# A change to a kernel

A Trainium2 kernel in raw Bass. Each change is traced through the code before it is run; then its result is given, and at the end why.

## The inputs

From the reference program:

~~~python
kernel_name = 'mk_hybrid_d1_jaxref_r8_f259c6'
~~~

The reference program's inputs, by name, type and shape:

~~~text
L0_attn_a_x: float32 [16, 256, 128]
L0_attn_a_head_dim_mask: int32 [128]
L0_attn_a_w_q: float32 [128, 128]
L0_attn_a_w_k: float32 [128, 128]
L0_attn_a_w_v: float32 [128, 128]
L0_attn_a_w_o: float32 [128, 128]
L0_attn_b_attn_W: float32 [128, 384]
L0_attn_b_attn_b: float32 [384]
L0_attn_b_out_W: float32 [128, 128]
L0_attn_b_out_b: float32 [128]
L0_ffn_router_w: float32 [128, 8]
L0_ffn_w1: float32 [8, 128, 512]
L0_ffn_b1: float32 [8, 512]
L0_ffn_w2: float32 [8, 512, 128]
L0_ffn_b2: float32 [8, 128]
L0_ffn_sw1: float32 [128, 512]
L0_ffn_sb1: float32 [512]
L0_ffn_sw2: float32 [512, 128]
L0_ffn_sb2: float32 [128]
~~~

## The kernel

This version passes the check below. Parts that the changes do not touch are left out, as marked.

~~~python
import math
from contextlib import ExitStack
import concourse.bass as bass
from concourse import mybir
ALU = mybir.AluOpType
ACT = mybir.ActivationFunctionType
AX = mybir.AxisListType
F32 = mybir.dt.float32
BF16 = mybir.dt.bfloat16
F32R = mybir.dt.float32r
I32 = mybir.dt.int32
U32 = mybir.dt.uint32
P = 128
SEQS, SEQ, D = 16, 256, 128
T = SEQS * SEQ
NT = T // P
PAIRS = SEQS // 2
E, F = 8, 512
FT = F // P
CAP = min(max(4, math.ceil(2 * 1.25 * T / E)), T)
CH = 2
CHUNKS = CAP // P // CH
NCH = E * CHUNKS
PIECES = T // (CH * P)
FRONT = (10, 9)
ITEMS = PIECES + NCH
SLOT_TILES = E * CHUNKS * CH
RING = 5
ROWS = 10
XR = 136
FAR = 65536.0
# ... lines 32 to 38 stand in the diff
LAYERS = 2
WB_LOADS = 11
LEAD, SECOND, PLACED = 5, 8, 5
LIMITS, GATES = 7, 14
START = 3
DISPATCHED = 7
def need(eng, sem, value):
    if value > 0:
        eng.wait_ge(sem, value)
def piece_of(l, w):
    if w < FRONT[l]:
        return w
    return w - NCH if w >= FRONT[l] + NCH else None
def item_of_chunk(l, c):
    return ITEMS * l + FRONT[l] + c
def item_of_piece(l, p):
    return ITEMS * l + (p if p < FRONT[l] else p + NCH)
def valid(pair):
    return 0 <= pair < PAIRS
def shifted_group(i, h, g, by):
    q = GRP * h + g + by
    return i + q // (2 * GRP), q // GRP % 2, q % GRP
class Signals:
    pass
def build(nc, x_in, hd_mask, w_q, w_k, w_v, w_o, attn_W, attn_b, out_W, out_b, router_w,
          w1, b1, w2, b2, sw1, sb1, sw2, sb2, out):
    with ExitStack() as ctx:
        def sb(name, shape, dt=F32):
            return ctx.enter_context(nc.sbuf_tensor(name, shape, dt))
        def sem(name):
            return ctx.enter_context(nc.semaphore(name))
# ... lines 70 to 75 stand in the diff
        ones_bf = sb("ones_bf", [P, P], BF16)
        rev = sb("rev", [P, E])
        neg_half = sb("neg_half", [P, 4])
        base_row = sb("base_row", [P, 32], BF16)
        first_slot = sb("first_slot", [P, E]); end_slot = sb("end_slot", [P, E])
        slot_id = sb("slot_id", [P, SLOT_TILES])
        wq = sb("wq", [P, D]); wk = sb("wk", [P, D]); wv = sb("wv", [P, D]); wo = sb("wo", [P, D])
        mask_i = sb("mask_i", [P, 1], I32); mask_f = sb("mask_f", [P, 1])
        wT = sb("wT", [P, 3, D])
        wo_m = sb("wo_m", [P, D])
        m_qk = sb("m_qk", [P, D])
        m_vo = sb("m_vo", [P, D])
        router = sb("router", [P, E])
        sw1_s = sb("sw1_s", [P, F]); sw2_s = sb("sw2_s", [P, FT, D])
        bias_rows = sb("bias_rows", [38, P]); bias_T = sb("bias_T", [P, 38])
        b2_b = sb("b2_b", [P, E, D]); sb2_b = sb("sb2_b", [P, D])
        x = sb("x", [P, NT, D])
        xnT_all = sb("xnT_all", [P, T])
        xr = sb("xr", [P, NT, XR])
# ... lines 95 to 98 left out
        xnT = sb("xnT", [P, 2, SEQ]); v_s = sb("v_s", [P, 2, 2, D])
# ... lines 100 to 111 left out
        bdk = sb("bdk", [P, 2, GRP, 4, SEQ], F32R)
        with ExitStack() as shared_place:
            xg = shared_place.enter_context(nc.sbuf_tensor("xg", [P, RING, CH, XR], F32))
            yo = shared_place.enter_context(nc.sbuf_tensor("yo", [P, RING, CH, D], F32))
        pt = sb("pt", [P, 2, 3, 512])
        qc = sb("qc", [P, 2, GRP, SEQ], F32R)
        qk32 = sb("qk32", [P, 2, SEQ])
        with ExitStack() as shared_place:
            probs = shared_place.enter_context(nc.sbuf_tensor("probs", [P, 2, 2, SEQ], F32))
            pT = shared_place.enter_context(nc.sbuf_tensor("pT", [P, 2, SEQ], F32))
            gT = shared_place.enter_context(nc.sbuf_tensor("gT", [P, SEQ], F32))
        qks = sb("qks", [P, 2, 2, 2, SEQ], F32R)
        oT = sb("oT", [P, GRP, SEQ])
        on = sb("on", [P, 2, HEADS, HD]); onT = sb("onT", [P, SEQ]); osum = sb("osum", [P, 2, HEADS])
        xT_hl = sb("xT_hl", [P, 2, 2, CH * P], F32R)
        sw1_hl = sb("sw1_hl", [P, 2, F], F32R)
        w1_hl = [sb(f"w1_hl{k}", [P, 2, F], F32R) for k in range(2)]
        hT = sb("hT", [P, 2, FT, CH * P])
        w1_s = [sb(f"w1_s{k}", [P, F]) for k in range(2)]
        w2_s = [sb(f"w2_s{k}", [P, FT, D]) for k in range(2)]
        row_cur = sb("row_cur", [P, ROWS, CH], U32)
# ... lines 133 to 139 stand in the diff
        S.const_pool = sem("const_pool")
        S.const_dve = sem("const_dve")
        S.x_head = sem("x_head")
        S.x_second = sem("x_second")
        S.x_tail = sem("x_tail")
        S.w_in = sem("w_in")
        S.w_moe_in = sem("w_moe_in")
        S.bias_in = sem("bias_in")
        S.bias_tr = sem("bias_tr")
        S.bias_set = sem("bias_set")
        S.w_tr = sem("w_tr")
        S.w_trs = sem("w_trs")
        S.wfold_mm = sem("wfold_mm")
        S.wfold = sem("wfold")
        S.zero_set = sem("zero_set")
# ... lines 155 to 161 stand in the diff
        S.ln_rstd = sem("ln_rstd")
        S.xn_ready = sem("xn_ready")
        S.xn_tr = sem("xn_tr")
        S.xnT_ready = sem("xnT_ready")
        S.gv_done = sem("gv_done")
        S.gT_ready = sem("gT_ready")
        S.v_ready = sem("v_ready")
        S.scores_done = sem("scores_done")
        S.max_ready = sem("max_ready")
        S.probs_ready = sem("probs_ready")
        S.probs_tr = sem("probs_tr")
        S.pT_ready = sem("pT_ready")
        S.y_done = sem("y_done")
        S.rsum_ready = sem("rsum_ready")
        S.attn_added = sem("attn_added")
        S.ln2_stats = sem("ln2_stats")
        S.ln2_mv = sem("ln2_mv")
        S.ln2_ve = sem("ln2_ve")
        S.ln2_rstd = sem("ln2_rstd")
        S.ln_nb = sem("ln_nb")
        S.ln2_nb = sem("ln2_nb")
        S.ln_nm = sem("ln_nm")
        S.ln2_nm = sem("ln2_nm")
        S.xn2_ready = sem("xn2_ready")
        S.xn2_tr = sem("xn2_tr")
        S.xn2T_ready = sem("xn2T_ready")
        S.logits_done = sem("logits_done")
        S.lead = sem("lead")
        S.exped = sem("exped")
        S.second = sem("second")
        S.counts_done = sem("counts_done")
        S.placed = sem("placed")
        S.limits = sem("limits")
        S.gated = sem("gated")
        S.slots1 = sem("slots1")
        S.slots2_even = sem("slots2_even")
        S.slots2_odd = sem("slots2_odd")
        S.xg_tr = sem("xg_tr")
        S.row_set = sem("row_set")
        S.xT_hi = sem("xT_hi")
        S.xT_ready = sem("xT_ready")
        S.w1_hi = sem("w1_hi")
        S.sw1_split = sem("sw1_split")
        S.w1_split = sem("w1_split")
        S.bias_added = sem("bias_added")
        S.h_done = sem("h_done")
        S.h_ready = sem("h_ready")
        S.yo_done = sem("yo_done")
        S.yo_ready = sem("yo_ready")
        S.w1_in0 = sem("w1_in0")
        S.w1_in1 = sem("w1_in1")
        S.y_in0 = sem("y_in0")
        S.y_in1 = sem("y_in1")
        S.comb = sem("comb")
        S.y_used = sem("y_used")
        S.tail_scaled = sem("tail_scaled")
        S.tail_half_dve = sem("tail_half_dve")
        S.tail_dve = sem("tail_dve")
        S.stored = sem("stored")
        S.wb_in = sem("wb_in")
        S.init_b = sem("init_b")
        S.tb_done = sem("tb_done")
        S.tb_ready = sem("tb_ready")
        S.qk_done = sem("qk_done")
        S.qk32_ready = sem("qk32_ready")
        S.vb_done = sem("vb_done")
        S.vb_ready = sem("vb_ready")
        S.hilo_hi = sem("hilo_hi")
        S.hilo_done = sem("hilo_done")
        S.qks_stored0 = sem("qks_stored0")
        S.qks_stored1 = sem("qks_stored1")
        S.bdk_in0 = sem("bdk_in0")
        S.bdk_in1 = sem("bdk_in1")
        S.qc_in0 = sem("qc_in0")
        S.qc_in1 = sem("qc_in1")
        S.a_done = sem("a_done")
        S.amax_done = sem("amax_done")
        S.negT_done = sem("negT_done")
        S.neg_set = sem("neg_set")
        S.c_done = sem("c_done")
        S.exp_done = sem("exp_done")
        S.aff_done = sem("aff_done")
        S.pv_done = sem("pv_done")
        S.ot_ready = sem("ot_ready")
        S.otr_done = sem("otr_done")
        S.osum_ready = sem("osum_ready")
        S.on_ready = sem("on_ready")
        S.onT_done = sem("onT_done")
        S.onT_ready = sem("onT_ready")
        S.pr_done = sem("pr_done")
        S.xb_added = sem("xb_added")
        S.ob_added = sem("ob_added")
        S.v_set = sem("v_set")
        gat = [sem(f"loaded{k}") for k in range(RING)]
        sca = [sem(f"scattered{k}") for k in range(RING)]
        y_back = [sem(f"y_back{k}") for k in range(PAIRS)]
# ... lines 258 to 264 stand in the diff
        def quad_pieces(l, q):
            return max(item_of_piece(l, 2 * q), item_of_piece(l, 2 * q + 1)) + 1
        def yb(w, l):
            if w < 4:
                return bank[(4, 6)[w % 2]]
            return bank[7 - w % 2]
        def counted(bk):
            return bk[:, 256:384].rearrange("p (t k e) -> p t k e", t=4, k=2)
        @block.sync
        def _(sp):
            sp.dma_start(x[:, 0:4, :], x_rows[:, 0:4, :]).then_inc(S.x_head, 16)
            sp.dma_start(x[:, 4:8, :], x_rows[:, 4:8, :]).then_inc(S.x_second, 16)
            sp.wait_ge(S.w_in, 16 * 5)
            sp.dma_start(x[:, 8:NT, :], x_rows[:, 8:NT, :]).then_inc(S.x_tail, 16)
            sp.wait_ge(S.zero_set, 1)
            zeros = xg[:, :, :, :].rearrange("p r c d -> p (r c d)")
            sp.dma_start(x_slots.rearrange("(p a r) d -> p a (r d)", p=P, a=8), zeros.unsqueeze(1).broadcast_to([P, 8, RING * CH * XR])
                         ).then_inc(S.slots_zeroed, 16)
            sp.dma_start(sw1_s[:, :], sw1).then_inc(S.w_moe_in, 16)
            sp.dma_start(sw2_s[:, :, :], sw2.rearrange("(f p) d -> p f d", p=P)).then_inc(S.w_moe_in, 16)
            sp.dma_start(b2_b[:, :, :], b2.unsqueeze(0).broadcast_to([P, E, D])).then_inc(S.w_moe_in, 16)
            sp.dma_start(sb2_b[:, :], sb2.unsqueeze(0).broadcast_to([P, D])).then_inc(S.w_moe_in, 16)
# ... lines 287 to 291 left out
            sp.dma_start(ob_b[:, :], out_b.unsqueeze(0).broadcast_to([P, D])).then_inc(S.wb_in, 16)
            sp.dma_start(bv_b[:, :, :], attn_b.rearrange("(h c d) -> c h d", c=3, d=HD)[2:3].broadcast_to([P, HEADS, HD])
# ... lines 294 to 303 left out
            def load(l, c):
# ... lines 305 to 307 left out
                rows = x_slots[CH * P * c:CH * P * (c + 1), :].rearrange("(p j) d -> p (j d)", j=CH)
                sp.dma_start(xg[:, g % RING, :, :].rearrange("p j d -> p (j d)"), rows).then_inc(gat[g % RING], 16)
            def chunk_loads(l):
                sp.wait_ge(S.slots1, 512 * (l + 1))
                sp.wait_ge(S.slots2_even, 256 * (l + 1))
                sp.wait_ge(S.slots2_odd, 256 * (l + 1))
                for c in range(RING):
                    load(l, c)
                for c in range(NCH):
                    if c + RING < NCH:
                        load(l, c + RING)
                    if c % CHUNKS == 1 and CHUNKS < c < NCH - CHUNKS:
                        weights(E * l + c // CHUNKS + 1)
            def rows_back(l):
                for r in range(RING):
                    sp.wait_ge(sca[r], 32 * (NCH // RING) * (l + 1))
            y_in = (S.y_in0, S.y_in1)
            def y_load(p, c):
                need(sp, (S.comb, S.y_used)[c], p)
                rows = y_rows[c * T + 512 * p:c * T + 512 * (p + 1), :].rearrange("(t q) d -> q t d", q=P)
                sp.dma_start(yab[:, c, :, :], rows).then_inc(y_in[c], 16)
            def restack(t, par):
                n = 2 * t + par
# ... lines 331 to 340 stand in the diff
                        r = HD * j
                        sp.dma_start(bdk[32 * part + r:32 * part + r + HD, par, :, j, :].bitcast(F32), rows[r:r + HD, :, half, 1, :]
                                     ).then_inc(k_in, 16)
                for part, half in enumerate((0, 0, 1)):
                    sp.dma_start(qc[32 * part:32 * part + 32, par, :, :].bitcast(F32), rows[:, :, half, 0, :]).then_inc(q_in, 16)
            def attn_b_pair(i):
                for h in range(2):
                    if valid(i + 3):
                        y_load(i + 3, h)
                    if valid(i + 1):
                        restack(i + 1, h)
            weights(0)
            weights(1)
# ... lines 354 to 367 stand in the diff
            weights(E + 1)
            rows_back(0)
            for p in range(2):
                for c in range(2):
                    y_load(p, c)
            for i in range(-1, PAIRS + 1):
                attn_b_pair(i)
            chunk_loads(1)
            rows_back(1)
            for q in range(PAIRS):
                for c in range(2):
                    rows = y_rows[c * T + 512 * q:c * T + 512 * (q + 1), :].rearrange("(t p) d -> p t d", p=P)
                    sp.dma_start(y_all[:, c, 4 * q:4 * q + 4, :], rows).then_inc(y_back[q], 16)
            for q in range(PAIRS):
                sp.wait_ge(S.tail_dve, q + 1)
                sp.dma_start(out_rows[:, 4 * q:4 * q + 4, :], x[:, 4 * q:4 * q + 4, :]).then_inc(S.stored, 16)
            sp.wait_ge(S.stored, 16 * PAIRS)
        @block.gpsimd
        def _(pool):
            n_const = 0
            def const(ins):
                nonlocal n_const
                n_const += 1
                return ins.then_inc(S.const_pool, 1)
# ... lines 392 to 400 stand in the diff
                                     base=0, pattern=[[1, P]], channel_multiplier=-1))
# ... lines 402 to 408 stand in the diff
            const(pool.iota(end_slot[:, :], [[CAP, E]], base=CAP, channel_multiplier=0, allow_small_or_imprecise_dtypes=True))
# ... lines 410 to 419 stand in the diff
                pool.wait_ge(S.ln_ve, n)
                pool.tensor_tensor(rstd[:, 4 * q:4 * q + 4], ve[:, 4 * q:4 * q + 4], neg_half[:, :], ALU.pow).then_inc(S.ln_rstd, 1)
            def shift_of(i):
                if i > 1:
                    pool.wait_ge(S.xn_ready, PAIRS + i)
                pool.tensor_scalar(nm[:, :], mv[:, 4 * i:4 * i + 4, 0], -1.0, 1.0, ALU.mult, ALU.mult).then_inc(S.ln_nm, 1)
                pool.wait_ge(S.ln_nm, i)
                pool.wait_ge(S.ln_rstd, PAIRS + i + 1)
                pool.tensor_tensor(nb[:, :], nm[:, :], rstd[:, 4 * i:4 * i + 4], ALU.mult).then_inc(S.ln_nb, 1)
            def shift2_of(i):
                need(pool, S.xn2_ready, PAIRS + i)
                pool.tensor_scalar(nm2[:, :], mv2[:, :, 0], -1.0, 1.0, ALU.mult, ALU.mult).then_inc(S.ln2_nm, 1)
                pool.wait_ge(S.ln2_nm, i + 1)
                pool.wait_ge(S.ln2_rstd, PAIRS + i + 1)
                pool.tensor_tensor(nb2[:, :], nm2[:, :], rstd2[:, :], ALU.mult).then_inc(S.ln2_nb, 1)
            def rstd2_of(n):
                pool.wait_ge(S.ln2_mv, n)
                if n > PAIRS + 1:
                    pool.wait_ge(S.xn2_ready, n - 1)
# ... lines 439 to 457 left out
            def scatter(l, c):
# ... lines 459 to 461 left out
                if c == 0:
                    if l == 0:
                        pool.wait_ge(S.bdk_zeroed, 16)
                    else:
                        pool.wait_ge(S.y_used, PAIRS)
                for j in range(CH):
                    pool.indirect_dma_start(y_rows, bass.IndirectOffsetOnAxis(ap=row_cur[:, g % ROWS, j:j + 1], axis=0),
                                            yo[:, g % RING, j, :], None, bounds_check=2 * T - 1, oob_is_err=False
                                            ).then_inc(sca[g % RING], 16)
            def attn_a():
                for q in range(7):
                    rstd_of(q, q + 1)
                rstd2_of(1)
                rstd_of(7, 8)
                rstd2_of(2)
                done = 0
                for i in range(2, PAIRS):
                    upto = 4 + DISPATCHED * (i - 2)
                    for k in range(done, upto):
                        dispatch(0, k)
                    done = upto
                    rstd2_of(i + 1)
                for k in range(done, 2 * NT):
                    dispatch(0, k)
            def attn_b_consts():
# ... lines 487 to 493 stand in the diff
                pool.memset(v_ext[:, :, :, :, 16 + HD + 1:32], 0.0)
                by_group = v_ext[:, :, :, :, :].rearrange("p a k (c b j) r -> p (a k c) b (j r)", c=2, b=2)
                for b in range(2):
                    for at in range(2):
                        col = by_group[:, :, b, :].rearrange("p c (j r) -> p c j r", r=32)[:, :, :, 16 * at + HD:16 * at + HD + 1]
                        a = pool.memset(col, 1.0 if at == b else 0.0)
                a.then_inc(S.init_b, 1)
            def causal(t, par, g):
                U = 2 * GRP * t + GRP * par + g
                pool.wait_ge(S.exp_done, 3 * U + 3)
                first = pt[:, g % 2, 0:2, :].rearrange("p u (j q) -> p (u j) q", j=2)[:, :, 0:P]
                second = pt[:, g % 2, 2, :].rearrange("p (j q) -> p j q", j=4)
                for blk in (first, second):
                    a = pool.affine_select(out=blk, in_=blk, compare_op=ALU.is_ge, fill=0.0, base=0,
                                           pattern=[[0, 4], [1, P]], channel_multiplier=-1)
                a.then_inc(S.aff_done, 1)
            def add_ob(i):
                pool.wait_ge(S.xn_ready, PAIRS + i + 1)
                xs = x[:, 4 * i:4 * i + 4, :]
                pool.tensor_tensor(xs, xs, ob_b[:, :].unsqueeze(1).broadcast_to([P, 4, D]), ALU.add).then_inc(S.ob_added, 1)
            def attn_b_pair(i):
                for h in range(2):
                    for g in range(GRP):
# ... lines 517 to 527 left out
                        k = 2 * GRP * (i - 3) + GRP * h + g - GRP
# ... lines 529 to 539 left out
            causal(PAIRS - 1, 1, GRP - 2)
            dispatch(1, k + 1)
            causal(PAIRS - 1, 1, GRP - 1)
# ... lines 543 to 550 left out
        def _(pe):
            def keep_busy(times):
                for _ in range(times):
                    pe.matmul(bank[4][:, 0:P], ident[:, :], ident[:, :], start=True, stop=True)
            pe.wait_ge(S.const_pool, N_CONST_POOL)
            keep_busy(8)
            pe.wait_ge(S.w_in, 16 * 5)
            for k, w in enumerate((wq, wk, wv)):
                m = pe.transpose(bank[1][:, k * P:(k + 1) * P], w[:, :], ident[:, :])
# ... lines 560 to 565 left out
            def a_transpose(n):
# ... lines 567 to 570 left out
                for j in range(2):
                    m = pe.transpose(RT_[:, j * P:(j + 1) * P], xn[:, 2 * par + j, :], ident[:, :])
                m.then_inc(S.xn_tr, 1)
            def a_project(n):
# ... lines 575 to 578 left out
                pe.matmul(GV_[:, 0:SEQ], m_qk[:, :], xnT[:, par, :], start=True, stop=True)
                for j in range(2):
                    m = pe.matmul(GV_[:, SEQ + j * P:SEQ + (j + 1) * P], xnT[:, par, j * P:(j + 1) * P], m_vo[:, :], start=True, stop=True)
                m.then_inc(S.gv_done, 1)
            def a_scores(n):
# ... lines 584 to 586 left out
                for q in range(2):
                    m = pe.matmul(SC_[par][:, q * SEQ:(q + 1) * SEQ], gT[:, q * P:(q + 1) * P], xnT[:, par, :], start=True, stop=True)
                m.then_inc(S.scores_done, 1)
            def a_probs_transpose(n):
# ... lines 591 to 593 left out
                for kt in range(2):
                    for q in range(2):
                        m = pe.transpose(PT_[:, kt * SEQ + q * P:kt * SEQ + (q + 1) * P], probs[:, par, q, kt * P:(kt + 1) * P], ident[:, :])
# ... lines 597 to 607 left out
            def r_transpose(n):
# ... lines 609 to 611 left out
                for j in range(4):
                    m = pe.transpose(R_[:, j * P:(j + 1) * P], xr[:, t + j, 0:D], ident[:, :])
# ... lines 614 to 620 left out
            def counts(n, bk):
# ... lines 622 to 624 left out
                kk, old, new = counted(bk), acc[:, (n + 1) % 2, :], acc[:, n % 2, :]
                mk = MK[:, 4 * q:4 * q + 4, :].unsqueeze(2).broadcast_to([P, 4, 2, 2 * E])
                pe.matmul(kk.rearrange("p t k e -> p t (k e)"), ones_bf[:, :], base_row[:, :].unsqueeze(1).broadcast_to([P, 4, 32]),
                          start=True, stop=False)
                pe.matmul(kk, before[:, :], mk, start=False, stop=False)
                if q > 0:
                    pe.matmul(kk.rearrange("p t k e -> p (t k) e"), ones_bf[:, :], old.unsqueeze(1).broadcast_to([P, 8, 2 * E]),
                              start=False, stop=False)
                pe.matmul(kk[:, :, 1, 0:E], ones_bf[:, :], new[:, E:2 * E].unsqueeze(1).broadcast_to([P, 4, E]), start=False, stop=False)
                for s in range(1, 4):
                    m = pe.matmul(kk[:, s:4], ones_bf[:, :], mk[:, 0:4 - s], start=False, stop=(s == 3))
                if q == PAIRS - 1:
                    m = pe.matmul(bk[:, 384:400], ones_bf[:, :], new, start=True, stop=True)
# ... lines 638 to 666 left out
            for i in range(-2, PAIRS):
                attn_a_pair(i)
                if i == -1:
                    pe.wait_ge(S.bias_in, 16 * 5)
                    pe.transpose(R_[:, 0:38], bias_rows[:, :], ident[0:38, 0:38]).then_inc(S.bias_tr, 1)
                    pe.wait_ge(S.bias_set, 1)
            HB = bank[0:4]
            XT = bank[4:6]
            def x_tr(l, c):
# ... lines 676 to 683 left out
                for j in range(CH):
                    m = pe.transpose(XT[c % 2][:, j * P:(j + 1) * P], xg[:, g % RING, j, 0:D], ident[:, :])
                m.then_inc(S.xg_tr, 1)
            def first_mm(l, w):
# ... lines 688 to 706 left out
                if w < 2 and l == 1:
                    pe.wait_ge((S.amax_done, S.exp_done)[w], 3 * GRP * SEQS)
                for f in range(FT):
                    bk = HB[2 * (w % 2) + f // 2]
                    for p, (wp, xp) in enumerate(((1, 0), (0, 1), (0, 0))):
                        m = pe.matmul(bk[:, (f % 2) * 256:(f % 2) * 256 + 256], wt[:, wp, f * P:(f + 1) * P],
# ... lines 713 to 739 left out
                        x_tr(l, c + 1)
                    first_mm(l, w)
                    if w == start + 1:
                        r_logits(last)
                    if w > 0:
                        second_mm(l, w - 1)
                    if w == start:
                        if l == 0:
                            pe.wait_ge(S.pT_ready, SEQS)
                            counts(last - 1, bank[5])
                        else:
                            pe.wait_ge(S.on_ready, SEQS)
                        r_transpose(last)
                    elif w == start + 2:
                        counts(last, bank[5])
                    if c == -1:
                        x_tr(l, 0)
            AB, CB, OB, MB, XB, ZB = bank[0:2], bank[2:4], bank[4], bank[5], bank[6], bank[7]
            def pass1(t, par, g, k):
# ... lines 759 to 779 stand in the diff
                pe.wait_ge(S.amax_done, 3 * U + 3)
                need(pe, S.neg_set, U)
                pe.transpose(MB[:, 0:P], negp[:, g % 2, :], ident[:, :]).then_inc(S.negT_done, 1)
            def pass2(t, par, g, k):
                U = 2 * GRP * t + GRP * par + g
                if k == 0:
                    pe.wait_ge(S.neg_set, U + 1)
                bk = CB[(g + k) % 2]
                need(pe, S.exp_done, 3 * U + k - 1)
                if k < 2:
                    for j in range(2):
                        m = pe.matmul(bk[:, j * SEQ:j * SEQ + SEQ], bdk[:, par, g, 2 * k + j, 0:P], qc[:, par, g, :],
                                      start=True, stop=True)
                else:
                    for j in range(4):
                        m = pe.matmul(bk[:, j * P:j * P + P], bdk[:, par, g, j, P:SEQ], qc[:, par, g, P:SEQ],
                                      start=True, stop=True)
                m.then_inc(S.c_done, 1)
            def values(t, par, g):
                n = 2 * t + par
                U = GRP * n + g
# ... lines 801 to 805 left out
                c0 = (g // 2) * SEQ
                for kt in range(2):
                    for j in range(4):
                        if kt == 0:
                            rhs = pt[:, g % 2, j // 2, (j % 2) * SEQ:(j % 2) * SEQ + SEQ]
                        else:
                            rhs = pt[:, g % 2, 2, j * P:j * P + P]
                        m = pe.matmul(OB[32 * j:32 * j + 32, c0 + kt * P:c0 + SEQ], v_ext[:, par, kt, 4 * g + j, :], rhs,
                                      start=(kt == 0 and g % 2 == 0), stop=(kt == 1 and g % 2 == 1))
                m.then_inc(S.pv_done, 1)
            def b_transpose(t, par):
# ... lines 817 to 820 left out
                for j in range(2):
                    m = pe.transpose(ZB[:, j * P:(j + 1) * P], xn[:, 2 * par + j, :], ident[:, :])
                m.then_inc(S.tb_done, 1)
            def b_project(t, par):
# ... lines 825 to 828 left out
                for c in range(2):
                    m = pe.matmul(XB[:, c * SEQ:(c + 1) * SEQ], w3[:, c, :, :].rearrange("p h d -> p (h d)"), xnT[:, par, :],
# ... lines 831 to 836 left out
            def o_back(t, par):
# ... lines 838 to 840 left out
                for qt in range(2):
                    for gg in range(2):
                        c = SEQ * qt + P * gg
                        m = pe.transpose(XB[:, c:c + P], oT[:, gg, qt * P:(qt + 1) * P], ident[:, :])
                m.then_inc(S.otr_done, 1)
            def on_transpose(t, par):
                n = 2 * t + par
                pe.wait_ge(S.on_ready, n + 1)
                for qt in range(2):
                    m = pe.transpose(XB[:, qt * P:(qt + 1) * P], on[:, qt, :, :].rearrange("p h d -> p (h d)"), ident[:, :])
                m.then_inc(S.onT_done, 1)
            def out_project(t, par):
# ... lines 853 to 855 left out
                for qt in range(2):
                    m = pe.matmul(XB[:, qt * P:(qt + 1) * P], onT[:, qt * P:(qt + 1) * P], ow[:, :], start=True, stop=True)
                m.then_inc(S.pr_done, 1)
            def attn_b_pair(i):
                for h in range(2):
                    for g in range(GRP):
# ... lines 862 to 886 left out
                        if g == 2:
# ... lines 888 to 895 left out
                            if valid(i - 3) and h == 0:
                                pe.wait_ge(S.neg_set, min(2 * GRP * i + g, GRP * SEQS))
# ... lines 898 to 905 left out
                        t, par, gg = shifted_group(i, h, g, -GRP)
# ... lines 907 to 950 left out
        def _(act):
            for dst, src in ((wq, w_q), (wk, w_k), (wv, w_v), (wo, w_o)):
                act.dma_start(dst[:, :], src).then_inc(S.w_in, 16)
# ... lines 954 to 963 left out
            def xnT_copy(n):
# ... lines 965 to 967 left out
                act.activation(xnT[:, n % 2, :], RT_[:, 0:SEQ], ACT.Copy).then_inc(S.xnT_ready, 1)
            def v_copy(n):
                need(act, S.y_done, n - 1)
                act.activation(v_s[:, n % 2, :, :].rearrange("p a d -> p (a d)"), GV_[:, SEQ:2 * SEQ], ACT.Copy).then_inc(S.v_ready, 1)
            def exps(n):
# ... lines 973 to 975 left out
                for q in range(2):
                    a = act.activation(probs[:, par, q, :], SC_[par][:, q * SEQ:(q + 1) * SEQ], ACT.Exp,
                                       bias=negmax[:, par, q:q + 1], accum_out=psums[:, par, q:q + 1])
                a.then_inc(S.probs_ready, 1)
            def g_copy(n):
                act.wait_ge(S.gv_done, n + 1)
                need(act, S.scores_done, n)
                act.activation(gT[:, :], GV_[:, 0:SEQ], ACT.Copy).then_inc(S.gT_ready, 1)
# ... lines 984 to 1026 left out
            act.activation(bq_s[:, :], bias_T[:, 36:37], ACT.Copy, scale=HD ** -0.5)
            HB = bank[0:4]
# ... lines 1029 to 1054 left out
            AB, CB, OB, MB, XB, ZB = bank[0:2], bank[2:4], bank[4], bank[5], bank[6], bank[7]
            def o_copy(t, par):
                n = 2 * t + par
                act.wait_ge(S.pv_done, GRP * (n + 1))
                need(act, S.otr_done, n)
                act.activation(oT[:, 0:2, :].rearrange("p g t -> p (g t)"), OB[:, :], ACT.Copy).then_inc(S.ot_ready, 1)
            def on_copy(t, par):
# ... lines 1062 to 1064 left out
                act.activation(onT[:, :], XB[:, 0:SEQ], ACT.Copy).then_inc(S.onT_ready, 1)
            def bt_copy(t, par):
# ... lines 1067 to 1069 left out
                act.activation(xnT[:, par, :], ZB[:, 0:SEQ], ACT.Copy).then_inc(S.tb_ready, 1)
            def qk_bias(t, par):
# ... lines 1072 to 1074 left out
                act.activation(qk32[:, 0, :], XB[:, 0:SEQ], ACT.Identity, bias=bq_s[:, 0:1], scale=HD ** -0.5)
                act.activation(qk32[:, 1, :], XB[:, SEQ:2 * SEQ], ACT.Identity, bias=bias_T[:, 37:38]).then_inc(S.qk32_ready, 1)
            def neg_copy(t, par, g):
                U = 2 * GRP * t + GRP * par + g
                act.wait_ge(S.negT_done, U + 1)
                act.activation(qc[96:P, par, g, 0:P], MB[96:P, 0:P], ACT.Copy)
                act.activation(qc[96:P, par, g, P:SEQ], MB[64:96, 0:P], ACT.Copy).then_inc(S.neg_set, 1)
            def exps_b(t, par, g):
                U = 2 * GRP * t + GRP * par + g
                need(act, S.pv_done, U - 1)
                for k in range(3):
                    act.wait_ge(S.c_done, 3 * U + k + 1)
                    act.activation(pt[:, g % 2, k, :], CB[(g + k) % 2][:, :], ACT.Exp).then_inc(S.exp_done, 1)
            def place_v(t, par):
                n = 2 * t + par
                act.wait_ge(S.vb_ready, n + 1)
                need(act, S.pv_done, GRP * (n - 1))
                for b in range(2):
                    a = act.activation(v_ext[:, par, :, :, :].rearrange("p k (c b j) r -> p (k c) b j r", c=2, b=2)[:, :, b, :, 16 * b:16 * b + HD],
                                       v_s[:, par, :, :].rearrange("p k (c b j d) -> p (k c) b j d", c=2, b=2, d=HD)[:, :, b], ACT.Copy)
# ... lines 1095 to 1112 left out
            def attn_b_pair(i):
                for h in range(2):
                    for g in range(GRP):
                        t, par, gg = shifted_group(i, h, g, -GRP)
# ... lines 1117 to 1141 left out
                        t, par, gg = shifted_group(i, h, g, GRP)
# ... lines 1143 to 1164 left out
        def _(dve):
# ... lines 1166 to 1207 left out
            def over_e(a):
                return a.unsqueeze(2).broadcast_to([P, 4, E])
            rev_b = rev[:, :].unsqueeze(1).broadcast_to([P, 4, E])
            logits = R_[:, 0:4 * E].rearrange("p (t e) -> p t e", t=4)
            def lead(n, k):
# ... lines 1213 to 1221 left out
                elif k == 2:
                    dve.scalar_tensor_tensor(out=t1[:, :, :], in0=S_[:, :, :], scalar=0.0, in1=rev_b, op0=ALU.is_ge, op1=ALU.mult
# ... lines 1224 to 1257 left out
            def placed(n, k, bk):
                q, done = n % PAIRS, PLACED * n + k
                rr = RR[:, 4 * q:4 * q + 4, :]
                if k == 0:
                    dve.wait_ge(S.counts_done, n + 1)
                    mk = MK[:, 4 * q:4 * q + 4, :].unsqueeze(2).broadcast_to([P, 4, 2, 2 * E])
                    dve.tensor_tensor(sel[:, :, :, :], mk, counted(bk), ALU.mult).then_inc(S.placed, 1)
# ... lines 1265 to 1269 left out
                elif k == 2:
                    dve.tensor_scalar(far[:, :, :], rr[:, :, 2:4], float(CAP), FAR, ALU.is_ge, ALU.mult).then_inc(S.placed, 1)
# ... lines 1272 to 1276 left out
            def limits(l, k):
                done = LIMITS * l + k
                slots = lambda a: a[:, :].rearrange("p (e s) -> p e s", e=E)
                over_s = lambda a: a[:, :].unsqueeze(2).broadcast_to([P, E, SLOT_TILES // E])
# ... lines 1281 to 1290 left out
                elif k == 3:
                    dve.tensor_tensor(slots(ge1), slots(slot_id), over_s(lim1), ALU.is_ge).then_inc(S.limits, 1)
                elif k == 4:
                    dve.wait_ge(S.limits, done)
                    dve.tensor_tensor(slots(ge2), slots(slot_id), over_s(lim2), ALU.is_ge).then_inc(S.limits, 1)
# ... lines 1296 to 1304 left out
            def gates(l, k):
# ... lines 1306 to 1309 left out
                lim = lim1[:, :].unsqueeze(1).broadcast_to([P, NT, E])
# ... lines 1311 to 1325 left out
                elif k == 7:
                    dve.scalar_tensor_tensor(out=gk[:, 0, :], in0=RR[:, :, 3], scalar=float(CAP), in1=gk[:, 0, :], op0=ALU.is_lt, op1=ALU.mult)
                    a = dve.scalar_tensor_tensor(out=es[:, :], in0=RR[:, :, 0], scalar=-1.0, in1=es[:, :], op0=ALU.mult, op1=ALU.is_ge)
                elif k == 8:
                    a = dve.tensor_tensor(gk[:, 1, :], gk[:, 1, :], es[:, :], ALU.mult)
                elif k == 9:
                    a = dve.tensor_tensor(gk[:, :, :], gk[:, :, :], zs[:, :].unsqueeze(1).broadcast_to([P, 2, NT]), ALU.mult)
# ... lines 1333 to 1338 left out
                else:
                    a = dve.tensor_tensor(gate[:, :, :], gk[:, :, :], den[:, :].unsqueeze(1).broadcast_to([P, 2, NT]), ALU.mult)
# ... lines 1341 to 1362 left out
            def x_split(l, w):
                n, p = ITEMS * l + w, piece_of(l, w)
                need(dve, S.h_done, n - 1)
                if p is not None:
                    dve.wait_ge(S.xn2T_ready, PAIRS * l + p // 2 + 1)
                    src = xnT_all[:, CH * P * p:CH * P * (p + 1)]
                else:
                    c = w - FRONT[l]
                    dve.wait_ge(S.xg_tr, NCH * l + c + 1)
                    src = bank[4 + c % 2][:, 0:CH * P]
                dve.tensor_copy(xT_hl[:, w % 2, 0, :], src).then_inc(S.xT_hi, 1)
                dve.wait_ge(S.xT_hi, n + 1)
                dve.tensor_tensor(xT_hl[:, w % 2, 1, :], src, xT_hl[:, w % 2, 0, :].bitcast(F32), ALU.subtract).then_inc(S.xT_ready, 1)
# ... lines 1376 to 1452 left out
            def bias_add(l, q):
                xs = x[:, 4 * q:4 * q + 4, :]
                dve.scalar_tensor_tensor(out=xs, in0=sb2_b[:, :].unsqueeze(1).broadcast_to([P, 4, D]),
# ... lines 1456 to 1474 left out
            def y_copy(l, w):
                n, p = ITEMS * l + w, piece_of(l, w)
                rows = yb(w, l)[:, 0:CH * P].rearrange("p (a d) -> p a d", a=CH)
                dve.wait_ge(S.yo_done, n + 1)
                if p is not None:
                    dve.wait_ge(S.bias_added, PAIRS * l + p // 2 + 1)
                    xs = x[:, CH * p:CH * p + CH, :]
                    dve.scalar_tensor_tensor(out=xs, in0=rows, scalar=SHARED_SCALE, in1=xs, op0=ALU.mult, op1=ALU.add
# ... lines 1483 to 1488 left out
                dve.tensor_tensor(yo[:, g % RING, :, :], rows, b2_b[:, e:e + 1, :].broadcast_to([P, CH, D]), ALU.add
# ... lines 1490 to 1546 left out
                dve.wait_ge(S.tail_scaled, q + 1)
                xs = x[:, 4 * q:4 * q + 4, :]
                dve.tensor_tensor(xs, xs, y_all[:, 1, 4 * q:4 * q + 4, :], ALU.add).then_inc(S.tail_dve, 1)
            y_in = (S.y_in0, S.y_in1)
            def combine(q, c):
                dve.wait_ge(y_in[c], 16 * (q + 1))
                if c == 0:
                    dve.wait_ge(S.yo_ready, quad_pieces(0, q))
                else:
                    dve.wait_ge(S.comb, q + 1)
                for j in range(4):
                    t = 4 * q + j
                    a = dve.scalar_tensor_tensor(out=x[:, t, :], in0=yab[:, c, j, :], scalar=gate[:, c, t:t + 1],
                                                 in1=x[:, t, :], op0=ALU.mult, op1=ALU.add)
                a.then_inc((S.comb, S.y_used)[c], 1)
            AB, CB, OB, MB, XB, ZB = bank[0:2], bank[2:4], bank[4], bank[5], bank[6], bank[7]
            def max_b(t, par, g, k):
                U = 2 * GRP * t + GRP * par + g
                if k == 0:
                    need(dve, S.negT_done, U - 1)
# ... lines 1567 to 1573 stand in the diff
                n = 2 * t + par
                dve.wait_ge(S.qk32_ready, n + 1)
                need(dve, (S.qks_stored0, S.qks_stored1)[par], 16 * t)
                dve.tensor_copy(qks[:, par, 0, :, :], qk32[:, :, :]).then_inc(S.hilo_hi, 1)
                dve.wait_ge(S.hilo_hi, n + 1)
                dve.tensor_tensor(qks[:, par, 1, :, :], qk32[:, :, :], qks[:, par, 0, :, :].bitcast(F32),
                                  ALU.subtract).then_inc(S.hilo_done, 1)
            def v_bias(t, par):
                n = 2 * t + par
                dve.wait_ge(S.vb_done, n + 1)
                need(dve, S.v_set, n - 1)
                dve.tensor_tensor(v_s[:, par, :, :], ZB[:, 0:SEQ].rearrange("p (k d) -> p k d", k=2),
                                  bv_b[:, :, :].rearrange("p h d -> p (h d)").unsqueeze(1).broadcast_to([P, 2, D]),
                                  ALU.add).then_inc(S.vb_ready, 1)
            def divide(t, par):
                n = 2 * t + par
                dve.wait_ge(S.otr_done, n + 1)
                need(dve, S.onT_done, n)
                o = XB[:, :].rearrange("p (q r) -> p q r", r=16)
                dve.reciprocal(osum[:, :, :].rearrange("p q h -> p (q h)"), o[:, :, HD]).then_inc(S.osum_ready, 1)
                dve.wait_ge(S.osum_ready, n + 1)
                dve.tensor_tensor(on[:, :, :, :].rearrange("p q h d -> p (q h) d"), o[:, :, 0:HD],
                                  osum[:, :, :].rearrange("p q h -> p (q h)").unsqueeze(2).broadcast_to([P, 2 * HEADS, HD]),
                                  ALU.mult).then_inc(S.on_ready, 1)
            def add_out(t, par):
# ... lines 1599 to 1602 left out
                dve.tensor_tensor(xs, xs, XB[:, 0:SEQ].rearrange("p (k d) -> p k d", k=2), ALU.add).then_inc(S.xb_added, 1)
# ... lines 1604 to 1610 left out
            def attn_b_pair(i):
                for h in range(2):
                    for g in range(GRP):
                        first = valid(i - 2) and h == 1 and g == 3
# ... lines 1615 to 1627 left out
                        if first:
# ... lines 1629 to 1635 left out
                        if first:
# ... lines 1637 to 1644 left out
                        if first:
# ... lines 1646 to 1663 left out
                        if first:
# ... lines 1665 to 1713 left out
def kernel(**inputs):
# ... lines 1715 to 1719 left out
    for name in _INS:
        a = np.ascontiguousarray(inputs[name])
        arrays[f"in_{name}"] = a
        args.append(nc.dram_tensor(f"in_{name}", a.shape, mybir.dt.from_np(a.dtype), kind="ExternalInput").ap())
    out = nc.dram_tensor("out_x", (SEQS, SEQ, D), F32, kind="ExternalOutput").ap()
# ... lines 1725 to 1727 left out
~~~

## The check

Each version is built for the chip and then run in the instruction-level simulator with its race detector on. The run must end, and the outputs must be finite and agree with the reference within bounds. A version can fail by a data race, a semaphore race, a deadlock, NaN or inf, wrong values, a read of memory that it has not written, or a refusal by the build. The simulator fills memory that was never written with NaN and refuses most reads of bytes that still belong to an earlier tile.

## Change 1, to the kernel above

~~~diff
--- before.py
+++ after.py
@@ -32,7 +32,8 @@
 OUT = 4.0 * T
 EPS = 1e-5
 TINY = 1.1920928955078125e-07
-MASKED = -1e30
+STEP, SPAN = 27, 5
+QUERY_EXP, KEY_EXP = 52, -61
 SHARED_SCALE = 0.1
 HEADS, HD = 16, 8
 GRP = HEADS // 4
@@ -70,6 +71,7 @@
         x_slots = nc.dram_tensor("x_slots", [E * CAP, XR], F32).ap()
         y_rows = nc.dram_tensor("y_rows", [2 * T, D], F32).ap()
         qk_rows = nc.dram_tensor("qk_rows", [2, P, 2, 2, SEQ], F32).ap()
+        mask_rows = nc.dram_tensor("mask_rows", [32, SEQ], F32).ap()
         bank = [ctx.enter_context(nc.psum_tensor(f"bank{k}", [P, 512], F32)) for k in range(8)]
         ident = sb("ident", [P, P])
         before = sb("before", [P, P], BF16)
@@ -133,7 +135,6 @@
         yab = sb("yab", [P, 2, 4, D])
         v_ext = sb("v_ext", [P, 2, 2, HEADS, 32])
         negp = sb("negp", [P, 2, P])
-        cmask = sb("cmask", [P, P], F32R); ident_r = sb("ident_r", [P, P], F32R)
         qkv_w = sb("qkv_w", [P, HEADS, 3, HD]); w3 = sb("w3", [P, 3, HEADS, HD]); ow = sb("ow", [P, D])
         bv_b = sb("bv_b", [P, HEADS, HD]); ob_b = sb("ob_b", [P, D]); bq_s = sb("bq_s", [P, 1])
         S = Signals()
@@ -155,7 +156,10 @@
         S.slots_zeroed = sem("slots_zeroed")
         S.rows_zeroed = sem("rows_zeroed")
         S.bdk_zeroed = sem("bdk_zeroed")
-        S.bdk_ones = sem("bdk_ones")
+        S.key_mask = sem("key_mask")
+        S.key_mask_in = sem("key_mask_in")
+        S.query_mask = sem("query_mask")
+        S.query_mask_out = sem("query_mask_out")
         S.ln_stats = sem("ln_stats")
         S.ln_mv = sem("ln_mv")
         S.ln_ve = sem("ln_ve")
@@ -258,7 +262,7 @@
         slots2 = (S.slots2_even, S.slots2_odd)
         x_rows = x_in.rearrange("b (h p) d -> p (b h) d", p=P)
         out_rows = out.rearrange("b (h p) d -> p (b h) d", p=P)
-        N_CONST_POOL = 19
+        N_CONST_POOL, KEY_MASK_STEPS = 16, 11
         block = ctx.enter_context(nc.Block())
         TAIL_SCALE = {52: (0, 1), 53: (2, 3), 54: (4, 5), 55: (6, 7)}
         TAIL_STEP = {53: (0, 1), 54: (2, 3), 55: (4, 5)}
@@ -331,10 +335,11 @@
                 rows_stored, k_in, q_in = ((S.qks_stored0, S.bdk_in0, S.qc_in0), (S.qks_stored1, S.bdk_in1, S.qc_in1))[par]
                 sp.wait_ge(S.hilo_done, n + 1)
                 need(sp, k_in, 16 * 12 * t)
-                need(sp, q_in, 48 * t)
+                need(sp, q_in, 64 * t)
                 sp.dma_start(qk_rows[par], qks[:, par, :, :, :].bitcast(F32)).then_inc(rows_stored, 16)
+                need(sp, S.c_done, 3 * GRP * (n - 1))
+                sp.dma_start(qc[96:P, par, :, :].bitcast(F32), mask_rows.unsqueeze(1).broadcast_to([32, GRP, SEQ])).then_inc(q_in, 16)
                 sp.wait_ge(rows_stored, 16 * t + 16)
-                need(sp, S.c_done, 3 * GRP * (n - 1))
                 rows = qk_rows[par].rearrange("(g r) a b t -> r g a b t", g=GRP)
                 for part, half in enumerate((0, 1, 0)):
                     for j in range(4):
@@ -354,14 +359,17 @@
             sp.dma_start(y_rows.rearrange("(p a r) d -> p a (r d)", p=P, a=8), zeros[:, 0:8 * D].unsqueeze(1).broadcast_to([P, 8, 8 * D])
                          ).then_inc(S.rows_zeroed, 16)
             sp.wait_ge(S.rows_zeroed, 16)
-            sp.dma_start(bdk[:, :, :, :, :].bitcast(F32).rearrange("p a g j t -> p (a g j t)"), y_rows.rearrange("(p r) d -> p (r d)", p=P)
-                         ).then_inc(S.bdk_zeroed, 16)
+            sp.dma_start(bdk[0:96, :, :, :, :].bitcast(F32).rearrange("p a g j t -> p (a g j t)"),
+                         y_rows.rearrange("(p r) d -> p (r d)", p=P)[0:96]).then_inc(S.bdk_zeroed, 16)
             sp.wait_ge(S.bdk_zeroed, 16)
-            sp.wait_ge(S.const_pool, N_CONST_POOL)
+            sp.wait_ge(S.key_mask, KEY_MASK_STEPS)
+            src = bdk[96:P, 0, 0, :, :].bitcast(F32).rearrange("p j t -> p (j t)").unsqueeze(1)
             for par in range(2):
-                for j in range(4):
-                    r = 96 + HD * j
-                    sp.dma_start(bdk[r:r + 1, par, :, j, :].bitcast(F32), oT[0:1, :, :]).then_inc(S.bdk_ones, 16)
+                sp.dma_start(bdk[96:P, par, 1 - par:GRP, :, :].bitcast(F32).rearrange("p g j t -> p g (j t)"),
+                             src.broadcast_to([32, GRP - 1 + par, 4 * SEQ])).then_inc(S.key_mask_in, 16)
+            sp.wait_ge(S.query_mask, SPAN + 1)
+            sp.dma_start(mask_rows, qc[96:P, 0, 0, :].bitcast(F32)).then_inc(S.query_mask_out, 16)
+            sp.wait_ge(S.query_mask_out, 16)
             sp.wait_ge(S.slots_zeroed, 16)
             chunk_loads(0)
             weights(E)
@@ -392,9 +400,8 @@
             const(pool.memset(ident[:, :], 0.0))
             const(pool.memset(before[:, :], 1.0))
             const(pool.memset(base_row[:, :], 0.0))
-            const(pool.memset(cmask[:, :].bitcast(F32), 0.0))
             const(pool.memset(neg_half[:, :], -0.5))
-            pool.wait_ge(S.const_pool, 5)
+            pool.wait_ge(S.const_pool, 4)
             const(pool.affine_select(out=ident[:, :], in_=ident[:, :], compare_op=ALU.not_equal, fill=1.0,
                                      base=0, pattern=[[-1, P]], channel_multiplier=1))
             const(pool.affine_select(out=before[:, :], in_=before[:, :], compare_op=ALU.is_gt, fill=0.0,
@@ -402,7 +409,7 @@
             const(pool.memset(ones_bf[:, :], 1.0))
             const(pool.iota(rev[:, :], [[-1, E]], base=E, channel_multiplier=0, allow_small_or_imprecise_dtypes=True))
             const(pool.memset(base_row[0:2, 0:E], 1.0))
-            pool.wait_ge(S.const_pool, 10)
+            pool.wait_ge(S.const_pool, 9)
             const(pool.iota(base_row[0:1, 0:E], [[-CAP, E]], base=-CAP, channel_multiplier=0, allow_small_or_imprecise_dtypes=True))
             const(pool.iota(base_row[0:1, E:2 * E], [[CAP, E]], base=0, channel_multiplier=0, allow_small_or_imprecise_dtypes=True))
             const(pool.iota(first_slot[:, :], [[CAP, E]], base=0, channel_multiplier=0, allow_small_or_imprecise_dtypes=True))
@@ -410,10 +417,36 @@
             const(pool.iota(slot_id[:, :], [[CH * P, NCH], [1, CH]], base=0, channel_multiplier=CH, allow_small_or_imprecise_dtypes=True))
             const(pool.iota(xr[:, :, D:D + 1], [[P, NT], [0, 1]], base=0, channel_multiplier=1, allow_small_or_imprecise_dtypes=True))
             const(pool.memset(xr[:, :, D + 1:XR], 0.0))
-            const(pool.memset(oT[0:1, :, :], 1.0))
-            const(pool.affine_select(out=cmask[:, :], in_=cmask[:, :], compare_op=ALU.is_ge, fill=MASKED,
-                                     base=0, pattern=[[-1, P]], channel_multiplier=1))
             assert n_const == N_CONST_POOL, n_const
+            def key_masks():
+                rows = bdk[96:P, 0, 0, :, :].rearrange("p j (a k) -> p (j a) k", a=2)
+                n = 0
+                def step(ins):
+                    nonlocal n
+                    n += 1
+                    ins.then_inc(S.key_mask, 1)
+                    pool.wait_ge(S.key_mask, n)
+                step(pool.memset(rows.bitcast(F32), -2.0 ** (KEY_EXP + STEP * SPAN)))
+                for m in range(SPAN, 0, -1):
+                    step(pool.affine_select(out=rows, in_=rows, compare_op=ALU.is_ge, pattern=[[0, 8], [1, P]], channel_multiplier=-SPAN,
+                                            base=4 * SPAN - m, fill=-2.0 ** (KEY_EXP + STEP * (m - 1)) if m > 1 else 0.0))
+                step(pool.affine_select(out=rows, in_=rows, compare_op=ALU.is_ge, pattern=[[0, 8], [0, P]], channel_multiplier=1,
+                                        base=-4, fill=0.0))
+                for j in range(4):
+                    step(pool.affine_select(out=bdk[96:P, 0, 0, j, :], in_=bdk[96:P, 0, 0, j, :], compare_op=ALU.not_equal,
+                                            pattern=[[0, SEQ]], channel_multiplier=1, base=-j, fill=1.0))
+                assert n == KEY_MASK_STEPS, n
+            def query_masks():
+                rows = qc[96:P, 0, 0, :].rearrange("p (a q) -> p a q", a=2)
+                pool.memset(rows.bitcast(F32), 0.0).then_inc(S.query_mask, 1)
+                for l in range(SPAN):
+                    pool.wait_ge(S.query_mask, l + 1)
+                    pool.affine_select(out=rows, in_=rows, compare_op=ALU.not_equal, pattern=[[0, 2], [1, P]], channel_multiplier=-SPAN,
+                                       base=4 * SPAN - l, fill=2.0 ** (QUERY_EXP - STEP * l)).then_inc(S.query_mask, 1)
+            pool.wait_ge(S.const_pool, N_CONST_POOL)
+            key_masks()
+            query_masks()
+            pool.wait_ge(S.query_mask, SPAN + 1)
             def rstd_of(q, n):
                 pool.wait_ge(S.ln_mv, n)
                 pool.tensor_scalar(ve[:, 4 * q:4 * q + 4], mv[:, 4 * q:4 * q + 4, 1], EPS, 1.0, ALU.add, ALU.mult).then_inc(S.ln_ve, 1)
@@ -487,7 +520,6 @@
                 pool.wait_ge(S.wb_in, 16 * WB_LOADS)
                 for c in range(3):
                     pool.tensor_copy(w3[:, c, :, :], qkv_w[:, :, c, :])
-                pool.tensor_copy(ident_r[:, :], ident[:, :])
                 pool.memset(negp[:, :, :], 0.0)
                 pool.memset(v_ext[:, :, :, :, 0:HD], 0.0)
                 pool.memset(v_ext[:, :, :, :, HD + 1:16 + HD], 0.0)
@@ -759,21 +791,20 @@
                 U = 2 * GRP * t + GRP * par + g
                 if k == 0:
                     if g == 0:
-                        pe.wait_ge((S.qc_in0, S.qc_in1)[par], 48 * t + 48)
+                        pe.wait_ge((S.qc_in0, S.qc_in1)[par], 64 * t + 64)
                         pe.wait_ge((S.bdk_in0, S.bdk_in1)[par], 16 * 12 * (t + 1))
                         if U == 0:
-                            pe.wait_ge(S.bdk_ones, 16 * 8)
+                            pe.wait_ge(S.key_mask_in, 16 * 2)
                 bk, qt = AB[(g + k) % 2], min(k, 1)
                 need(pe, S.amax_done, 3 * U + k - 1)
-                q = qc[0:96, par, g, qt * P:qt * P + P]
+                q = qc[:, par, g, qt * P:qt * P + P]
                 if k == 0:
-                    pe.matmul(bk[:, :], q, bdk[0:96, par, g, :, 0:P], start=True, stop=False)
-                    m = pe.matmul(bk[:, :], ident_r[:, :], cmask[:, :].unsqueeze(1).broadcast_to([P, 4, P]),
-                                  start=False, stop=True)
+                    m = pe.matmul(bk[:, :], q, bdk[:, par, g, :, 0:P], start=True, stop=True)
                 else:
-                    pe.matmul(bk[:, :], q, bdk[0:96, par, g, 2 * k - 2:2 * k, :], start=True, stop=False)
-                    m = pe.matmul(bk[:, :].rearrange("p (j k) -> p j k", j=2)[:, :, P:SEQ], ident_r[:, :],
-                                  cmask[:, :].unsqueeze(1).broadcast_to([P, 2, P]), start=False, stop=True)
+                    halves = bk[:, :].rearrange("p (j k) -> p j k", j=2)
+                    heads = bdk[:, par, g, 2 * k - 2:2 * k, :]
+                    pe.matmul(halves[:, :, 0:P], q[0:96], heads[0:96, :, 0:P], start=True, stop=True)
+                    m = pe.matmul(halves[:, :, P:SEQ], q, heads[:, :, P:SEQ], start=True, stop=True)
                 m.then_inc(S.a_done, 1)
             def neg_transpose(t, par, g):
                 U = 2 * GRP * t + GRP * par + g
@@ -1567,7 +1598,7 @@
                 dve.wait_ge(S.a_done, 3 * U + k + 1)
                 heads, first = (4, 0) if k == 0 else (2, 2 * k - 2)
                 c0 = 64 if k else 96
-                dst = negp[:, g % 2, c0:c0 + 32].rearrange("p (j r) -> p j r", r=8)[:, first:first + heads, 0]
+                dst = negp[:, g % 2, c0 + first:c0 + first + heads]
                 dve.tensor_reduce(dst, AB[(g + k) % 2][:, :].rearrange("p (j k) -> p j k", j=heads), AX.X, ALU.max,
                                   negate=True).then_inc(S.amax_done, 1)
             def split(t, par):
~~~

### Trace

1. The hunks in order.
   - Constants: MASKED goes; STEP, SPAN, QUERY_EXP and KEY_EXP arrive.
   - DRAM: `mask_rows` [32, 256] is added.
   - SBUF: `cmask` and `ident_r` are removed.
   - Semaphores: `bdk_ones` goes; `key_mask`, `key_mask_in`, `query_mask` and `query_mask_out` arrive.
   - N_CONST_POOL goes from 19 to 16.
   - `restack`: a fourth `q_in` DMA fills qc rows 96 to 127, and the `c_done` wait moves up.
   - SP setup: bdk is zeroed on rows 0 to 95 only; key rows are replicated and query rows stored.
   - Pool: constants are trimmed; `key_masks` and `query_masks` are added; the `ident_r` copy is removed.
   - PE `pass1`: the mask is now part of the contraction; waits become 64 and 32.
   - DVE `max_b`: negp columns are packed with step 1 instead of 8.

2. Constant counts. Before the first wait come ident, before, base_row and neg_half: 4, as in `wait_ge(S.const_pool, 4)`. Two selects, ones_bf, rev and a base_row memset make 9, matching the second wait. Two base_row iotas, first_slot, end_slot, slot_id, the xr iota and the xr memset make 16. The assert holds. The key steps are 1 + 5 + 1 + 4 = 11, and the query increments are 1 + 5 = 6 = SPAN + 1.

3. What do the key rows hold? Take p as the partition within the operand and b = p - 4. The memset gives -2^(-61+135) = -2^74. The select for m keeps where 20 - m - 5p + k >= 0, that is k - 5b >= m. With d = k - 5b, m=5 fills -2^47 for d<5, m=4 fills -2^20 for d<4, m=3 fills -2^-7 for d<3, m=2 fills -2^-34 for d<2, and m=1 fills 0 for d<1. So d <= 0 gives 0, d = 1..4 gives -2^(27d-61), and d >= 5 gives -2^74. Then `base=-4` zeroes p < 4, and the four last selects put 1.0 on row 96+j of head j only.

4. What do the query rows hold? Equality is q = 5b + l, with fill 2^(52-27l). Each q of 0 to 127 meets exactly one row (b up to 25, p up to 29); rows p < 4 stay 0 because q would be negative. This reading takes p from the operand's first partition, 96; `4 * SPAN` fits only that reading. The Trainium skill does not say how the select counts its channel, so some doubt stays here.

5. Does the product mask correctly? For query l and key offset d the exponent is -9 + 27(d - l). At d = l + 1 it is -2^18 = -262144, which keeps masked scores from winning the max. For l = 4, d >= 5 it is 2^(74-56) = 2^18 as well. On the diagonal with l >= 1 it is -2^-9, and for d < l at most 2^-36 in size. The largest is 2^74 * 2^52 = 2^126, finite in fp32, and only one row contributes per query, so no sum overflows. The -2^-9 can shift only the subtracted maximum, which softmax cancels. No wrong value comes from it.

6. Does the -2^74 leak into `pass2`? There the contraction also covers rows 96 to 127. `neg_copy` has by then replaced qc rows 96 on with MB rows 96:128 for the first query half and 64:96 for the second. `max_b` writes columns 96..99 at k=0, 64..65 at k=1 and 66..67 at k=2; the rest of negp is zero from `pool.memset(negp[:, :, :], 0.0)`. Thus rows 100 to 127 of qc are 0, and 0 times a finite value is 0. Row 96+j carries head j's negative maximum and meets the 1.0 on that row of head j's keys. The packing agrees on both sides.

7. Is `pass1` legal and complete? At k=0, 128 queries run against four heads of 128 keys: 512 columns, one bank. At k=1, `halves[:, :, 0:P]` takes 256 columns from 96 rows unmasked, and P:SEQ takes 256 from 128 rows masked. Both have start=True. The PSUM page says start clears bits of the whole bank but not data, and nothing accumulates afterwards, so the first half survives. The increment sits on the second matmul, and the TensorE page has matmuls completing in program order. The operands remain SBUF F32R with PSUM output. Neither half is a small row tile.

8. Can `neg_copy` overwrite qc rows 96 on while `pass1` now reads them? ACT waits `negT_done, U + 1`; PE issues that transpose after `amax_done, 3 * U + 3`; DVE reaches that count only after `a_done, 3 * U + k + 1` for k = 2. All three reads of U are finished. This new hazard is closed by the existing chain.

9. `restack` by hand. n=0: the need values are zero or below; qk_rows is stored, the mask DMA is issued, then `rows_stored` 16, twelve k DMAs and three q DMAs. q_in reaches 64, which PE awaits as 64·0 + 64. n=2 (t=1): `need(q_in, 64)`, then `c_done` 12·1 = 12, which is every `pass2` of n=0, so the mask DMA cannot overwrite negatives in use. n=15 (t=7, par=1): q_in1 448 and c_done 168 = through n=13; PE waits for 512. Each wait needs the full sum of a batch, so no partial DMA count can satisfy it. Moving the `c_done` wait ahead of `rows_stored` adds no cycle: the store it passes needs no engine's progress.

10. First writers of bdk rows 96 to 127. Pool writes par 0, group 0 (4·256 elements). SP waits `key_mask` 11 and copies to groups 1..3 of par 0 (`GRP - 1 + 0` = 3) and 0..3 of par 1 (4). All eight blocks are covered, and source and destinations are disjoint. PE waits `key_mask_in` 32 at U=0, which through SP also covers Pool's block. The zero DMA touches only partitions 0 to 95, so it cannot collide with Pool; its source slice [96, 8192] matches bdk's 2·4·4·256.

11. Staging in qc. Pool fills qc[96:128, 0, 0]; SP waits `query_mask` 6, stores to `mask_rows`, and waits `query_mask_out` 16 before anything later on that queue. The first restack read of `mask_rows` and write of qc follow. Is qc overlaid by xg or yo? xg is 5440 B and yo 5120 B, 10560 in all, within pt's 12288; qc follows pt. The early staging is undisturbed.

12. Removed things. The oT ones row fed only the removed DMAs in the printed code; `o_copy` writes oT before `o_back` reads it. Hidden lines could still name MASKED, `ident_r` or `cmask`; no printed line does. SP drops its `const_pool` wait, but Pool runs `key_masks` only after 16. Pool's mask code waits on nothing outside Pool, so no deadlock arises. Every Pool step that reads its predecessor waits for it.

13. Weighing. No ordering, coverage, count or arithmetic fault was found. The riskiest new access is PE reading qc rows 96 to 127 between the mask DMA and `neg_copy`; it is closed by the 64t + 64 wait in front and by `negT_done` behind. The remaining doubt is the channel origin at partition 96 and the left-out lines. The forecast is a pass.

Verdict before the run: it passes the check (chance of passing: 88 in 100).

### Result

The version passed the check. It also gave the right result on a Trainium2 chip.

## Why change 1 passed

A near version failed with a data race:

~~~text
RaceCondition: Serialization hazard (Pool instruction with Q7 core 6 writing SBUF partitions 96-111 then Pool instruction with Q7 core 0 writing SBUF partitions 96-111): the earlier instruction is Pool instruction #21 and engine Pool is only synchronized with Pool instructions through #14 when the current instruction issues; two Q7 cores both reading, or both writing, the same 16 SBUF partitions at the same time can corrupt data and hang the Pool engine (seen on trn2 hardware). Make the Pool engine wait for the earlier instruction's completion before it issues the current one.
Earlier instruction:
[cut]
~~~

From that version to this one:

~~~diff
--- before.py
+++ after.py
@@ -444,6 +444,8 @@
                     pool.affine_select(out=rows, in_=rows, compare_op=ALU.not_equal, pattern=[[0, 2], [1, P]], channel_multiplier=-SPAN,
                                        base=4 * SPAN - l, fill=2.0 ** (QUERY_EXP - STEP * l)).then_inc(S.query_mask, 1)
+            pool.wait_ge(S.const_pool, N_CONST_POOL)
             key_masks()
             query_masks()
+            pool.wait_ge(S.query_mask, SPAN + 1)
             def rstd_of(q, n):
                 pool.wait_ge(S.ln_mv, n)
~~~

The place that could most easily break is the Pool queue where `key_masks()` begins. Its operand starts at partition 96 (`bdk[96:P, ...]`). Q7 cores are counted from the operand's start, so core 0 writes partitions 96-111 there. The constants just before, such as the `xr` iota and memset, start at partition 0, so core 6 writes 96-111.

The near version's message supplies the rule. Two Q7 cores writing the same 16 partitions must be separated by a wait or an explicit drain, even where the bytes differ. The GPSIMD page of the Trainium skill adds that consecutive Pool instructions are no barrier between cores.

The near version lacks `pool.wait_ge(S.const_pool, N_CONST_POOL)`; the last `const_pool` wait before the masks is then for 9 of 16. The message has core 6, then core 0, with Pool synchronized only through #14 when #21 is the earlier instruction. The pair is likely a late constant and the memset that opens `key_masks`. The added wait for 16 closes it.

Inside the mask code, `step` waits after every instruction, and each query select waits for the previous count. The other added line, `pool.wait_ge(S.query_mask, SPAN + 1)`, guards the way back to operands starting at partition 0, as in `rstd_of`. No run without only that line is shown.

The trace in hindsight. The forecast was right, but the trace reached the deciding hazard only in part. Step 12 says "Pool runs `key_masks` only after 16", which is the protecting wait, yet uses it to cover SP's dropped `const_pool` wait and not for two cores on partitions 96-111. Its test, "Every Pool step that reads its predecessor waits for it", covers reads only; the near version failed on two writes. The wait after `query_masks` was not examined, and step 13 ranked the qc rows as riskiest.

The recounted numbers hold: 4, 9, 16, 11 and 6 counts; exponents 18 and 126; waits 64, 168, 448 and 512. 

Step 4's channel origin stays a guess: the pass supports it without isolating it. Step 11 guessed placement, and step 12 left hidden names open; the successful build answers those names.

To carry over. When Pool compute code switches between operands starting at partition 0 and at partition 96, count the Q7 cores from each start and check for a completion wait at both switches, even where the instructions share no bytes.
